# A change to a kernel

A Trainium2 kernel in raw Bass. Each change is traced through the code before it is run; then its result is given, and at the end why.

## The inputs

The reference program's inputs, by name, type and shape:

~~~text
L0_attn_x: float32 [2, 1024, 128]
L0_attn_qkv_w: float32 [384, 128]
L0_attn_qkv_b: float32 [384]
L0_attn_out_w: float32 [128, 128]
L0_attn_out_b: float32 [128]
L0_ffn_ln1_weight: float32 [128]
L0_ffn_ln1_bias: float32 [128]
L0_ffn_ln2_weight: float32 [128]
L0_ffn_ln2_bias: float32 [128]
L0_ffn_qkv_weight: float32 [256, 128]
L0_ffn_proj_weight: float32 [128, 128]
L0_ffn_router_weight: float32 [128, 8]
L0_ffn_moe_w1: float32 [8, 128, 512]
L0_ffn_moe_w2: float32 [8, 512, 128]
~~~

## The kernel

This version passes the check below. Parts that the changes do not touch are left out, as marked.

~~~python
from contextlib import ExitStack
import concourse.bass as bass
from concourse import mybir
F32 = mybir.dt.float32
BF16 = mybir.dt.bfloat16
U32 = mybir.dt.uint32
ALU = mybir.AluOpType
ACT = mybir.ActivationFunctionType
AX = mybir.AxisListType
P = 128
S = 2
N = 1024
D = 128
H = 16
DH = D // H
NB = N // P
NT = S * NB
# ... lines 18 to 24 left out
SCALE = float(DH) ** -0.5
# ... lines 26 to 29 left out
K_MAX = ROW_MAX
K_EXP = ROW_MAX + PARTS
SLOTS = 4
# ... lines 33 to 35 left out
V_BANK = (2, 7, 6, 0)
TURN_BANK = (4, 5, 3, 4)
W_BANK, LATE_BANK, LAST_BANK = 3, 1, 2
TC = 4
UNITS_C = H // 2
UNITS = NT // TC * UNITS_C
# ... lines 42 to 49 left out
SMALL = 3
EXPERTS = 8
TOP = 2
CAP = 640
CT = CAP // P
F = 512
FT = F // P
KV = 8
# ... lines 58 to 69 stand in the diff
 STATS2, ROOT2, X2, T2, LOGITS, LESS_MAX, EXP_LOGITS, ROUTE_A, ROUTE_B, RANK, SLOT, SCATTER0, SCATTER1, SCATTER2,
 SCATTER3, FOLD) = range(33)
STAGES = FOLD + 1
ENTRIES = (PROJECT, T1, QKV_MM, ATT_T, PROJECT2, T2, LOGITS, RANK, FOLD)
FIRST_AT = {RECIP_A: 3, RECIP_B: 4, TURN: 5, PROJECT: 6, HID: 6, STATS0: 6, ROOT0: 7, X1: 7, L1: 9, T1: 10, QKV_MM: 11,
# ... lines 75 to 154 left out
def body(nc, t):
    with ExitStack() as ctx:
        def sb(name, shape, dt=F32):
            return ctx.enter_context(nc.sbuf_tensor(name, shape, dt))
        def sem(name):
            return ctx.enter_context(nc.semaphore(name))
        ps = ctx.enter_context(nc.psum_tensor("ps", [P, 8, 512], F32))
        x_tok, ident = sb("x_tok", [P, NT, D]), sb("ident", [P, P])
# ... lines 163 to 170 left out
        before, ones = sb("before", [P, P], BF16), sb("ones", [P, P], BF16)
        expert_rank, expert_base = sb("expert_rank", [P, TC * EXPERTS]), sb("expert_base", [P, TC * EXPERTS])
        to_row = sb("to_row", [P, TOP, NT])
        zeros, blank = sb("zeros", [P, 8 * D]), sb("blank", [P, CT, XW])
# ... lines 175 to 186 left out
        slope_eye = sb("slope_eye", [P, H, P], BF16)
        v_unit = sb("v_unit", [P, SLOTS, NB, 4, 32])
# ... lines 189 to 194 left out
        qkv = sb("qkv", [P, NT, QKV])
        x_t = qkv[:, 0:8, :].rearrange("p a n -> p (a n)")
        proj = qkv[:, 8:12, :].rearrange("p (b a) n -> p b (a n)", b=2)
        rest = qkv[:, 12:16, :].rearrange("p (b a) n -> p b (a n)", b=2)
        got = qkv
# ... lines 200 to 205 stand in the diff
        l1 = sb("l1", [P, 2, TC, D])
        prod_mix = sb("prod_mix", [P, 2, TC, 2, D])
        prod, mix = prod_mix[:, 0], prod_mix[:, 1]
        less, weighed = (a.rearrange("p b t d -> p (b t d)")[:, 0:2 * D].rearrange("p (b d) -> p b d", b=2)
                         for a in (mix, prod))
        row_of = [sb(f"row_of{k}", [P, NT, XW]) for k in range(TOP)]
        stats = sb("stats", [P, 2, TC, 6])
        mv = [sb(f"mv{i}", [P, NT, 2]) for i in range(3)]
        last_stats = sb("last_stats", [P, NT, 6])
        var_eps = [sb(f"var_eps{i}", [P, NT]) for i in range(4)]
        rstd = [sb(f"rstd{i}", [P, NT]) for i in range(4)]
        shift, normed_var = sb("shift", [P, NT]), sb("normed_var", [P, NT])
# ... lines 218 to 225 left out
        top = [sb(f"top{k}", [P, TC]) for k in range(TOP)]
        hots = sb("hots", [P, TOP, TC * EXPERTS])
# ... lines 228 to 241 left out
        y_out = [prod_mix[:, u].rearrange("p b t d -> p (b t d)")[:, 0:CAP].rearrange("p (a d) -> p a d", a=CT)
                 for u in range(2)]
        columns = [sb(f"columns{u}", [P, CT, 2]) for u in range(2)]
        y_to = [sb(f"y_to{u}", [P, CT], U32) for u in range(2)]
        ld_w, ld_bias, ld_const, ld_slopes = sem("ld_w"), sem("ld_bias"), sem("ld_const"), sem("ld_slopes")
        ld_x = [sem(f"ld_x{g}") for g in range(NT // 4)]
        w_turned, w_kept = sem("w_turned"), sem("w_kept")
        x_turned, x_kept = sem("x_turned"), [sem(f"x_kept{g}") for g in range(NT // 4)]
# ... lines 250 to 268 left out
        small_loaded, expert_w_loaded, filled = sem("small_loaded"), sem("expert_w_loaded"), sem("filled")
# ... lines 270 to 284 left out
        scattered = sem("scattered")
        w_loaded = [sem(f"w_loaded{u}") for u in range(2)]
        x_loaded = [sem(f"x_loaded{u}") for u in range(2)]
        e_turned, e_kept = sem("e_turned"), sem("e_kept")
# ... lines 289 to 300 stand in the diff
            return SPANS[c][1]
        def tiles(c):
            return range(SPANS[c][0], SPANS[c][0] + width(c))
        def chunk(c):
# ... lines 305 to 328 left out
        def first_copies(y, e):
            c, half = piece(y)[1:]
            rows = slice(DH * head_of(0, e), DH * head_of(0, e) + DH)
            for i in range(PARTS):
                to = slice(PARTS * DH * i, PARTS * DH * (i + 1))
                if c == 0:
                    yield (q_stacks[to, 0, HALF * e:HALF * (e + 1)],
                           parts[rows, y, i, :].unsqueeze(1).broadcast_to([DH, PARTS, HALF]))
                else:
                    yield k_stacks[to, 0, e, HALF * half:HALF * (half + 1)], parts[rows, y, :, :]
        def fetch_group(eng, g):
# ... lines 340 to 345 stand in the diff
            body(0, 0)
            with eng.Fori(0, (E_ - 4) // 2) as turn:
                for u in (1, 2):
                    body(turn * 2 + u, u % 2)
            for e in range(E_ - 3, E_):
                body(e, e % 2)
        def has(e, ahead):
            return not isinstance(e, int) or e + ahead < E_
        @block.sync
        def _(sp):
            for g in range(NT // 4):
                s, blk = 4 * g // NB, 4 * g % NB
                sp.dma_start(x_tok[:, 4 * g:4 * g + 4, :], t["x"][s, blk * P:(blk + 4) * P, :].rearrange(
                    "(a p) d -> p a d", p=P)).then_inc(ld_x[g], 16)
                if g == 1:
                    with nc.allow_non_contiguous_dma(reason="one value per partition"):
                        for c in range(2):
                            sp.dma_start(bias_qk[:, c:c + 1], t["qkv_b"].rearrange("(h c d) -> c h d", c=3, d=DH)[c]
                                         .unsqueeze(2)).then_inc(ld_columns, 16)
            sp.dma_start(bias_all[:].rearrange("p h c d -> p (h c d)"),
                         t["qkv_b"].partition_broadcast(P)).then_inc(ld_bias, 16)
            def first_stack(y):
                sp.wait_ge(q3_ready, y + 1)
                for out, src in first_copies(y, 1):
                    sp.dma_start(out, src).then_inc(loaded_direct, 16)
# ... lines 371 to 419 left out
            def load_heads(c, first, last):
# ... lines 421 to 423 left out
                rows = slice(P // n * first, P // n * last)
# ... lines 425 to 436 left out
            for b in range(3):
                sp.wait_ge(parts_saved[b], SAVED[b])
# ... lines 439 to 441 left out
            for m in range(UNITS):
# ... lines 443 to 445 left out
                if m + 3 < UNITS:
                    if m > 0:
                        sp.wait_ge(ring_full, EXP_PLACE[m - 1, NB - 1, 1] + 1)
                    if m + 3 == UNITS_C:
                        sp.wait_ge(parts_saved[3], SAVED[3])
                    if m + 3 == 2 * UNITS_C:
                        sp.wait_ge(rest_saved, 16 * sum(1 if piece(y)[1] else PARTS for y in range(4, 8)))
# ... lines 453 to 461 left out
            def load_w(e, u):
                one = bass.ds(e, 1)
                sp.dma_start(w1[u][:], t["w1"][one].rearrange("o h f -> (o h) f")).then_inc(w_loaded[u], 16)
                sp.dma_start(w2[u][:], t["w2"][one].rearrange("o (a p) h -> p (o a) h", p=P)).then_inc(w_loaded[u], 16)
            def load_x(e, u):
                sp.dma_start(x_in[u], xd.rearrange("(e a p) w -> e p a w", a=CT, p=P)[bass.ds(e, 1)]
                             .rearrange("o p a w -> (o p) a w")).then_inc(x_loaded[u], 16)
            sp.wait_ge(scattered, 16 * TOP * NT)
            load_x(0, 0)
            load_x(1, 1)
            def body(e, u):
                if has(e, 2):
                    sp.wait_ge(e_kept, e + 1)
                    load_x(e + 2, u)
                    sp.wait_ge(y_full, e + 1)
# ... lines 477 to 485 stand in the diff
                    sp.wait_ge(normed_rest, g - 3)
                sp.dma_start(t["out"][lo // NB, lo % NB * P:(lo % NB + hi - lo) * P, :].rearrange("(a p) d -> p a d", p=P),
                             x_tok[:, lo:hi, :]).then_inc(written, 16)
            sp.wait_ge(written, 16 * len(LAST_GROUPS))
        @block.gpsimd
        def _(pool):
            pool.dma_start(distance[:], t["c_distance"]).then_inc(ld_const, 16)
            pool.dma_start(slope_eye[:, 0:4, :], t["c_slope_eye"][0:4].rearrange("h p n -> p h n")).then_inc(ld_const, 16)
# ... lines 494 to 498 left out
            pool.memset(v_unit[:, :, :, 0:2, :], 0.0).then_inc(v_zeros, 1)
# ... lines 500 to 502 left out
            for k in range(SLOTS):
                r = k % 2
                pool.memset(v_unit[:, k, :, 0:2, 16 + DH * r:16 + DH * (r + 1)], 1.0).then_inc(v_ones, 1)
# ... lines 506 to 556 left out
            def fetch(m):
# ... lines 558 to 561 left out
                if m == 4:
                    pool.wait_ge(late_row, 16)
                    pool.wait_ge(x_turned, NT // 4)
                    pool.tensor_tensor(x_tok[:], x_tok[:], out_b[:].unsqueeze(1).broadcast_to([P, NT, D]),
                                       ALU.add).then_inc(b_added, 1)
                if m == 0:
# ... lines 568 to 570 left out
                    pool.memset(zeros[:], 0.0).then_inc(late_set, 1)
                    pool.memset(blank[:], 0.0).then_inc(late_set, 1)
                    pool.wait_ge(late_set, 2)
                    pool.memset(blank[:, :, TO:TO + 1], float(TOP * NT * P)).then_inc(late_set, 1)
# ... lines 575 to 583 left out
                if m == 12:
                    pool.wait_ge(late_kept, 6)
                    pool.memset(mean_of[:], 1.0 / D).then_inc(fold_ready, 1)
                    pool.tensor_copy(ln1_rows[:], ln[:, 1:2].broadcast_to([D, P])).then_inc(fold_ready, 1)
                    pool.tensor_copy(ln2_rows[:], ln[:, 3:4].broadcast_to([D, P])).then_inc(fold_ready, 1)
                    pool.tensor_scalar(wq_fold, wq_t[:], ln[:, 0:1], None, ALU.mult).then_inc(fold_ready, 1)
                    pool.tensor_scalar(router_fold[:], router[:], ln[:, 2:3], None, ALU.mult).then_inc(fold_ready, 1)
# ... lines 591 to 601 left out
                if 4 <= m < 4 + EXPERTS:
                    e = m - 4
                    pool.dma_start(xd[e * CAP:(e + 1) * CAP, :].rearrange("(p a) w -> p (a w)", p=P),
                                   blank[:].rearrange("p a w -> p (a w)")).then_inc(filled, 16)
                i, rows = m - 4 - EXPERTS, 8 * P
# ... lines 607 to 612 stand in the diff
                    for k in range(SLOTS):
                        r = k % 2
                        pool.memset(v_unit[:, k, :, 2:4, 16 + DH * r:16 + DH * (r + 1)], 1.0).then_inc(v_ones, 1)
                    pool.wait_ge(v_ones, 2 * SLOTS)
                if m == UNITS_C:
                    pool.wait_ge(small_loaded, 16 * SMALL_DMAS)
                    for k in range(TOP):
                        pool.tensor_copy(row_of[k][:, :, TO], to_row[:, k, :]).then_inc(rows_ready, 1)
            def inverse_root(i, src, c):
# ... lines 622 to 624 left out
                pool.tensor_scalar(var_eps[i][:, chunk(c)], mv[src][:, chunk(c), 1], EPS, None,
                                   ALU.add).then_inc(var_raised[i], 1)
                pool.wait_ge(var_raised[i], c + 1)
                pool.tensor_tensor(rstd[i][:, chunk(c)], var_eps[i][:, chunk(c)], minus_half[:, 0:width(c)],
                                   ALU.pow).then_inc(rstd_ready[i], 1)
            def root_of_normed(c):
                mine = (slice(None), chunk(c))
                for k in range(2):
                    pool.wait_ge(rstd_ready[0] if k == 0 else unit_var, c + 1)
                    pool.tensor_tensor(normed_var[mine], mv[0][:, chunk(c), 1] if k == 0 else normed_var[mine],
                                       rstd[0][mine], ALU.mult).then_inc(unit_var if k == 0 else normed_var_ready, 1)
                pool.wait_ge(normed_var_ready, c + 1)
                pool.tensor_scalar(var_eps[1][mine], normed_var[mine], EPS, None, ALU.add).then_inc(var_raised[1], 1)
                pool.wait_ge(var_raised[1], c + 1)
                pool.tensor_tensor(rstd[1][mine], var_eps[1][mine], minus_half[:, 0:width(c)], ALU.pow).then_inc(rstd_ready[1], 1)
            def root_of_both(c):
                mine = (slice(None), chunk(c))
                pool.wait_ge(var_ready[0], c + 1)
                pool.tensor_scalar(var_eps[1][mine], mv[0][:, chunk(c), 1], 1.0 + EPS, EPS * EPS, ALU.mult,
                                   ALU.add).then_inc(var_raised[1], 1)
# ... lines 645 to 647 left out
            def late(stage, c):
                b = c % 2
                if stage == TURN and c < SMALL:
                    pool.wait_ge(den_inverse, inverses_by(c))
                    pool.tensor_tensor(turned[:, b, :].rearrange("p (q n) -> p q n", q=2), heads[:, b, :, 0, :],
                                       heads[:, b, :, 1, :], ALU.mult).then_inc(heads_kept, 1)
                if stage == HID and c < SMALL:
                    pool.wait_ge(ring_read, LATE_PLACE[PROJECT, c] + 1)
                    pool.tensor_tensor(hid[:, b].rearrange("p a d -> p (a d)"),
                                       rows_of(x_tok, c), moved[:, b, :],
                                       ALU.add).then_inc(hid_ready, 1)
# ... lines 659 to 664 left out
                if stage == X1 and c < SMALL:
                    pool.wait_ge(rstd_ready[0], c + 1)
                    for j, a in enumerate(tiles(c)):
                        last = pool.tensor_scalar(x_tok[:, a, :], hid[:, b, j, :], mv[0][:, a, 0:1], rstd[0][:, a:a + 1],
# ... lines 669 to 678 left out
                if stage == X2:
                    if c < PER_S:
                        pool.wait_ge(rstd_ready[2], c + 1)
                        for j, a in enumerate(tiles(c)):
                            last = pool.tensor_scalar(row_of[0][:, a, 0:D], hid[:, b, j, :], mv[1][:, a, 0:1],
                                                      rstd[2][:, a:a + 1], ALU.subtract, ALU.mult)
                        last.then_inc(x2_ready, 1)
                    pool.wait_ge(x2_ready, c + 1)
                    pool.tensor_copy(row_of[1][:, chunk(c), 0:D], row_of[0][:, chunk(c), 0:D]).then_inc(rows_ready, 1)
                    pool.wait_ge(hid2_ready, c + 1)
                    pool.tensor_tensor(rows_of(x_tok, c),
                                       rows_of(x_tok, c),
                                       hid[:, b, 0:width(c)].rearrange("p a d -> p (a d)"), ALU.add).then_inc(base_ready, 1)
                if SCATTER0 <= stage <= SCATTER3:
                    if stage == SCATTER0:
                        if c == 0:
                            pool.wait_ge(filled, 16 * FILLS)
                        pool.wait_ge(rows_ready, TOP + c + 1)
                        pool.wait_ge(slots_ready, c + 1)
                    first = (stage - SCATTER0) * SCATTERS
                    for i in range(first, first + SCATTERS):
                        k, j = i // width(c), i % width(c)
                        pool.indirect_dma_start(
                            out=xd, out_offset=bass.IndirectOffsetOnAxis(ap=slot_u[c][:, k, j:j + 1], axis=0),
                            in_=row_of[k][:, tiles(c)[j], :], in_offset=None, bounds_check=E_ * CAP - 1,
                            oob_is_err=False).then_inc(scattered, 16)
# ... lines 705 to 709 left out
            pool.dma_start(slope_eye[:, 4:H, :], t["c_slope_eye"][4:H].rearrange("h p n -> p h n")).then_inc(ld_slopes, 16)
# ... lines 711 to 722 left out
                    late(stage, c)
                if m + 2 < UNITS:
                    split_max(m + 2)
            for stage, c in TAIL:
# ... lines 727 to 735 stand in the diff
                        in_=y_out[u][:, a, :], in_offset=None, bounds_check=TOP * NT * P - 1,
                        oob_is_err=False).then_inc(y_sent[u], 16)
            for e in range(E_):
                body(e, e % 2)
        @block.tensor
        def _(pe):
            def turn_tokens(g):
                pe.wait_ge(ld_x[g], 16)
                for j in range(4):
                    mm = pe.transpose(ps[:, TURN_BANK[g], j * P:(j + 1) * P], x_tok[:, 4 * g + j, :], ident[:])
                mm.then_inc(x_turned, 1)
# ... lines 747 to 751 left out
            def project_v(g):
                for j in range(4):
                    tile = 4 * g + j
                    mm = pe.matmul(ps[:, V_BANK[g], j * P:(j + 1) * P], x_t[:, tile * P:(tile + 1) * P], w_t[:, 2, :],
                                   start=True, stop=True)
                mm.then_inc(v_ready, 1)
            pe.wait_ge(ld_w, 32)
            for a in range(3):
                mm = pe.transpose(ps[:, W_BANK, a * P:(a + 1) * P], w_nat[:, a, :], ident[:])
            mm.then_inc(w_turned, 1)
# ... lines 762 to 797 left out
            def scores(out, lhs, rhs, m, e, at):
                mm = pe.matmul(out, lhs, rhs, start=True, stop=at is None)
                if at is not None:
                    mm = pe.matmul(out[:, at:at + P], slope_eye[:, head_of(m, e), :], distance[:], start=False, stop=True)
                return mm
            def max_half(m, i, h):
# ... lines 804 to 807 left out
                mm = scores(max_pair(k)[:, h, :], q_stacks[0:K_MAX, m % SLOTS, P * i:P * (i + 1)],
# ... lines 809 to 834 left out
            def exp_half(m, j, e):
                n, per = N // heads_in(m), heads_in(m) // 2
                out, at = ring_bank(EXP_PLACE[m, j, e]), P * (j - first_block(m))
                for i in range(per):
                    mm = scores(out[:, n * i:n * (i + 1)], keys(m, per * e + i)[0:K_EXP, P * j:P * (j + 1)],
                                queries(m, per * e + i)[0:K_EXP], m, per * e + i, at if 0 <= at < n else None)
                mm.then_inc(ring_full, 1)
            def values(m, group, half):
                for j in range(GROUP * group, GROUP * (group + 1)):
# ... lines 844 to 851 left out
                    for c in range(4):
                        mm = pe.matmul(ps_o[32 * c:32 * c + 32, :], v_unit[:, m % SLOTS, j, c * heads_in(m) // 4, :],
# ... lines 854 to 857 left out
            def late(stage, c):
# ... lines 859 to 895 left out
                if stage == ATT_T:
                    if c < PER_S:
                        mm = pe.matmul(ring_bank(n), wv_t[:], turned[:, b, :], start=True, stop=True)
                    else:
                        pe.wait_ge(att_ready, c - PER_S + 1)
                        out = ring_bank(n)
                        for j in range(w):
                            mm = pe.transpose(out[:, j * P:(j + 1) * P], l1[:, b, j, :], ident[:])
                if stage == PROJECT2:
                    pe.wait_ge(ring_read, reads_by(LATE_PLACE[ATT_T, c]) + 1)
                    out = ring_bank(n)
                    for j in range(w):
                        mm = pe.matmul(out[:, j * P:(j + 1) * P], turned[:, b, j * P:(j + 1) * P], wp_t[:],
                                       start=True, stop=True)
                if stage == T2:
# ... lines 911 to 915 left out
                    for j, a in enumerate(tiles(c)):
                        mm = pe.transpose(out[:, j * P:(j + 1) * P],
                                          row_of[0][:, a, 0:D] if c < PER_S else hid[:, b, j, :], ident[:])
                if stage == LOGITS:
# ... lines 920 to 928 left out
                    for j in range(w):
                        mm = pe.matmul(out[:, j * EXPERTS:(j + 1) * EXPERTS], turned[:, b, j * P:(j + 1) * P],
                                       router[:] if c < PER_S else router_fold[:], start=True, stop=True)
                if stage == RANK:
                    pe.wait_ge(hot_ready, c + 1)
                    out = ring_bank(n)[:, 0:w * EXPERTS]
                    mm = pe.matmul(out, before[:], hot_any[:, chunk(c), :].rearrange("p a e -> p (a e)"),
                                   start=True, stop=False)
                    for j, a in enumerate(tiles(c)[:-1]):
                        mm = pe.matmul(out[:, (j + 1) * EXPERTS:], ones[:],
                                       hot_any[:, a, :].unsqueeze(1).broadcast_to([P, w - 1 - j, EXPERTS]),
                                       start=False, stop=(c == 0 and j == w - 2))
                    if c > 0:
                        pe.wait_ge(seen_ready, c)
                        mm = pe.matmul(out, ones[:], seen[:, c % 2].unsqueeze(1).broadcast_to([P, w, EXPERTS]),
# ... lines 944 to 989 left out
            def turn_x(e, u):
                pe.wait_ge(x_loaded[u], (e // 2 + 1) * 16 if isinstance(e, int) else (e - u) * 8 + 16)
                if not (isinstance(e, int) and e < 1):
                    pe.wait_ge(e_kept, e)
                for a in range(CT):
                    mm = pe.transpose(ps[:, a // 4, (a % 4) * P:(a % 4 + 1) * P], x_in[u][:, a, 0:D], ident[:])
                mm.then_inc(e_turned, 1)
            def up(e, u):
                pe.wait_ge(e_kept, e + 1)
                if not (isinstance(e, int) and e < 2):
                    pe.wait_ge(w_loaded[u], e // 2 * 32 if isinstance(e, int) else (e - u) * 16)
                for f in range(FT):
                    if not (isinstance(e, int) and e == 0 and f < 2):
                        pe.wait_ge(h_kept, e * FT + (f - 1))
                    for h in range(2):
                        mm = pe.matmul(ps[:, 2 + 2 * (f % 2) + h, 0:CAP // 2], w1[u][:, f * P:(f + 1) * P],
                                       x_in_t[u][:, h * CAP // 2:(h + 1) * CAP // 2], start=True, stop=True)
                    mm.then_inc(h_full, 1)
            def down(e, u):
                if not (isinstance(e, int) and e < 1):
                    pe.wait_ge(y_kept, e)
                for f in range(FT):
                    pe.wait_ge(h_kept, e * FT + (f + 1))
                    for a in range(CT):
                        mm = pe.matmul(ps[:, 6 + a // 4, (a % 4) * P:(a % 4 + 1) * P],
                                       act_t[u][:, f, a * P:(a + 1) * P], w2[u][:, f, :],
                                       start=(f == 0 and a % 4 == 0), stop=(f == FT - 1 and a in (3, CT - 1)))
                mm.then_inc(y_full, 1)
            pe.wait_ge(expert_w_loaded, 16 * WEIGHT_DMAS)
            pe.wait_ge(slots_ready, BANDS)
            turn_x(0, 0)
# ... lines 1021 to 1027 stand in the diff
                                       start=(f == 0), stop=(f == FT - 1))
                    mm.then_inc(tile_full, 1)
            def body(e, u):
                if has(e, 1):
                    turn_x(e + 1, 1 - u)
                if isinstance(e, int) and e == E_ - 1:
                    down_last(e, u)
                    return
                down(e, u)
# ... lines 1037 to 1042 stand in the diff
            act.dma_start(w_nat[:], t["qkv_w"].rearrange("(a p) d -> p a d", p=P)).then_inc(ld_w, 16)
            act.wait_ge(x_turned, 1)
            act.copy(x_t[:, 0:512], ps[:, TURN_BANK[0], :]).then_inc(x_kept[0], 1)
            def project(y):
                c, b = piece(y)[1], y % 2
# ... lines 1048 to 1051 left out
                act.activation(out, ps[:, PIECE_BANK[y], :], ACT.Identity,
                               bias=(bias_q_scaled[:, 0:1] if c == 0 else bias_qk[:, 1:2]),
                               scale=(SCALE if c == 0 else 1.0)).then_inc(qf_ready, 1)
# ... lines 1055 to 1058 left out
            def save(y):
                s, c, half = piece(y)
                cols = slice(half * 512, (half + 1) * 512)
                if c == 0:
                    for b, ready in enumerate((q1_ready, q2_ready, q3_ready)):
# ... lines 1064 to 1112 left out
            def late(stage, c):
                b, w = c % 2, width(c)
                if stage == L1 and c < SMALL:
                    act.wait_ge(x1_ready, c + 1)
                    act.wait_ge(rstd_ready[1], c + 1)
                    for j, a in enumerate(tiles(c)):
                        last = act.activation(l1[:, b, j, :], x_tok[:, a, :], ACT.Identity, scale=rstd[1][:, a:a + 1])
# ... lines 1120 to 1139 left out
                if stage == T1 and c < SMALL:
                    if c == 0:
                        act.wait_ge(small_loaded, 16 * SMALL_DMAS)
                    act.activation(turned[:, b, 0:w * P], bank, ACT.Identity, bias=ln[:, 1:2],
                                   scale=ln[:, 0:1]).then_inc(ring_read, 1)
# ... lines 1145 to 1157 left out
                if stage == T2 and c < PER_S:
                    act.activation(turned[:, b, 0:w * P], bank, ACT.Identity, bias=ln[:, 3:4],
                                   scale=ln[:, 2:3]).then_inc(ring_read, 1)
# ... lines 1161 to 1180 left out
            def body(e, u):
                for f in range(FT):
                    act.wait_ge(h_full, e * FT + (f + 1))
                    if not (isinstance(e, int) and e < 2) and f == 0:
                        act.wait_ge(y_full, e - 1)
                    act.activation(act_t[u][:, f, :].rearrange("p (h n) -> p h n", h=2),
                                   ps[:, 2 + 2 * (f % 2):4 + 2 * (f % 2), 0:CAP // 2],
                                   ACT.Gelu).then_inc(h_kept, 1)
            body(0, 0)
            body(1, 1)
            with act.Fori(0, (E_ - 2) // 2) as turn:
# ... lines 1192 to 1201 stand in the diff
                    act.wait_ge(last_var, g + 1)
                    act.activation(var_eps[3][:, lo:hi], mv[2][:, lo:hi, 1], ACT.Sqrt,
                                   bias=eps_column[:, 0:1]).then_inc(last_root, 1)
                if g > 0:
# ... lines 1206 to 1212 stand in the diff
        def _(dve):
            dve.wait_ge(w_turned, 1)
            for c in range(3):
                dve.tensor_copy(w_t[:, c, :].rearrange("p (h d) -> p h d", h=H),
                                ps[:, W_BANK, 0:3 * D].rearrange("p (h c d) -> p c h d", h=H, c=3)[:, c]
# ... lines 1218 to 1223 left out
            dve.tensor_scalar(bias_q_scaled[:], bias_qk[:, 0:1], SCALE, None, ALU.mult).then_inc(bq_ready, 1)
# ... lines 1225 to 1235 left out
            def keep_v(g):
                s, blk = g // 2, 4 * (g % 2)
                dve.wait_ge(v_ready, g + 1)
                for a in range(4):
                    last = dve.tensor_tensor(
# ... lines 1241 to 1243 left out
                last.then_inc(v_kept, 1)
# ... lines 1245 to 1264 left out
            def done(ins):
                n[0] += 1
                ins.then_inc(chain, 1)
                dve.wait_ge(chain, n[0])
            def norm_stats(i, src, c):
                for j in range(width(c)):
                    last = dve.bn_stats(stats[:, i, j, :], src[:, j, :])
                done(last)
                for j, a in enumerate(tiles(c)):
                    last = dve.bn_aggr(mv[i][:, a, :], stats[:, i, j, :])
# ... lines 1275 to 1299 left out
            def late(stage, c):
# ... lines 1301 to 1322 left out
                if stage == X1 and c >= SMALL:
                    dve.wait_ge(rstd_ready[0], c + 1)
                    for j, a in enumerate(tiles(c)):
                        last = dve.tensor_scalar(x_tok[:, a, :], hid[:, b, j, :], mv[0][:, a, 0:1], rstd[0][:, a:a + 1],
                                                 ALU.subtract, ALU.mult)
                    last.then_inc(x1_ready, 1)
                if stage == SCORE and c == PER_S:
                    dve.wait_ge(ring_read, reads_by(LATE_PLACE[QKV_MM, c]) + entries(QKV_MM, c))
                    for pos in range(2):
                        for r in range(2):
                            last = dve.tensor_tensor(query_head(prod[:, 0:w], pos, r), head_cols(c, 1, DH * r),
# ... lines 1334 to 1395 left out
                if stage == X2 and c >= PER_S:
                    dve.wait_ge(rstd_ready[2], c + 1)
                    for j, a in enumerate(tiles(c)):
                        last = dve.tensor_scalar(row_of[0][:, a, 0:D], hid[:, b, j, :], mv[1][:, a, 0:1],
# ... lines 1400 to 1449 left out
                if stage == SLOT:
# ... lines 1451 to 1464 left out
                    dve.tensor_scalar(slot_u[c][:], slot_f[:, :, 0:w], float(EXPERTS * CAP), None,
                                      ALU.add).then_inc(slots_ready, 1)
                    if c < LAST:
# ... lines 1468 to 1470 left out
                        else:
                            dve.tensor_tensor(seen[:, (c + 1) % 2], seen[:, c % 2], newly[:], ALU.add).then_inc(seen_ready, 1)
# ... lines 1473 to 1485 left out
            def keep_x(e, u):
                dve.wait_ge(e_turned, e + 1)
                if not (isinstance(e, int) and e < 2):
                    dve.wait_ge(h_full, e * FT - FT)
                    dve.wait_ge(y_kept, e - 1)
                dve.tensor_copy(columns[u][:], x_in[u][:, :, TO:XW])
                dve.tensor_scalar(x_in_t[u], ps[:, 0:2, :].rearrange("p a n -> p (a n)")[:, 0:CAP],
                                  ln[:, 2:3], ln[:, 3:4], ALU.mult, ALU.add).then_inc(e_kept, 1)
            def keep_y(e, u):
                dve.wait_ge(y_full, e + 1)
                if not (isinstance(e, int) and e < 2):
                    dve.wait_ge(y_sent[u], (e - u) * (16 * CT // 2))
                dve.wait_ge(e_kept, e + 1)
                dve.tensor_copy(y_to[u][:], columns[u][:, :, 0])
                for a in range(CT):
                    last = dve.tensor_scalar(y_out[u][:, a, :], ps[:, 6 + a // 4, (a % 4) * P:(a % 4 + 1) * P],
                                             columns[u][:, a, 1:2], None, ALU.mult)
                last.then_inc(y_kept, 1)
            keep_x(0, 0)
            keep_x(1, 1)
            keep_y(0, 0)
            keep_x(2, 0)
            keep_y(1, 1)
            keep_x(3, 1)
            with dve.Fori(0, (E_ - 4) // 2) as turn:
# ... lines 1511 to 1536 stand in the diff
                    last.then_inc(last_var, 1)
                if g > 0:
                    lo, hi = LAST_GROUPS[g - 1]
                    dve.wait_ge(last_root, g)
                    done(dve.reciprocal(rstd[3][:, lo:hi], var_eps[3][:, lo:hi]))
                    dve.scalar_tensor_tensor(out=shift[:, lo:hi], in0=mv[2][:, lo:hi, 0], scalar=-1.0,
                                             in1=rstd[3][:, lo:hi], op0=ALU.mult, op1=ALU.mult).then_inc(last_scale, 1)
# ... lines 1544 to 1550 stand in the diff
    def bf16_bits(a):
        return (np.asarray(a, np.float32).view(np.uint32) >> 16).astype(np.uint16)
    n = np.arange(N)
    lo, hi = n % P, n // P * P
    slope = 0.5 ** np.arange(H)
# ... lines 1556 to 1558 left out
    alibi_q = np.concatenate([mine, mine, mine * lo])
    alibi_k = slope[:, None, None] * np.concatenate([sign * (hi - P * np.arange(NB)[:, None]), sign * lo, -sign])[None]
    eye = np.eye(P)
    distance = -np.abs(np.arange(P)[:, None] - np.arange(P)[None, :])
    rows, cols = np.arange(P)[:, None], np.arange(P)[None, :]
    experts_ = np.arange(EXPERTS)
    return {
# ... lines 1566 to 1568 left out
        "c_minus": bf16_bits(-np.ones((PARTS, N))),
        "c_slope_eye": bf16_bits(slope[:, None, None] * eye[None]),
        "c_distance": bf16_bits(distance),
        "c_before": bf16_bits(rows < cols),
        "c_experts": np.stack([np.tile(EXPERTS - experts_, TC),
                               np.tile(CAP * experts_ - EXPERTS * CAP, TC)]).astype(np.float32),
        "c_to_row": (TOP * (P * np.arange(NT)[None, None, :] + np.arange(P)[:, None, None])
                     + np.arange(TOP)[None, :, None]).astype(np.float32),
    }
def program(nc, t):
    t["q_dram"] = nc.dram_tensor("q_dram", [S, H, PARTS, DH, N], BF16).ap()
    t["k_dram"] = nc.dram_tensor("k_dram", [S, H, DH, PARTS, N], BF16).ap()
    t["out_dram"] = nc.dram_tensor("out_dram", [PAIRS, 2 * DH, 8, QUARTER], F32).ap()
# ... lines 1582 to 1587 stand in the diff
    "L0_attn_out_b": "out_b", "L0_ffn_ln1_weight": "ln1_w", "L0_ffn_ln1_bias": "ln1_b",
    "L0_ffn_ln2_weight": "ln2_w", "L0_ffn_ln2_bias": "ln2_b", "L0_ffn_qkv_weight": "qkv_w2",
    "L0_ffn_proj_weight": "proj_w", "L0_ffn_router_weight": "router", "L0_ffn_moe_w1": "w1", "L0_ffn_moe_w2": "w2",
}
def kernel(**inputs):
# ... lines 1593 to 1598 left out
    for short, value in {**named, **constants()}.items():
        a = _np.ascontiguousarray(value)
        arrays[f"in_{short}"] = a
        ap = nc.dram_tensor(f"in_{short}", a.shape, mybir.dt.from_np(a.dtype), kind="ExternalInput").ap()
        t[short] = ap.bitcast(BF16) if a.dtype == _np.uint16 else ap
    t["out"] = nc.dram_tensor("out_0", [S, N, D], F32, kind="ExternalOutput").ap()
    program(nc, t)
    return _run(nc, [arrays], core_ids=[0]).results[0]["out_0"]
~~~

## The check

Each version is built for the chip and then run in the instruction-level simulator with its race detector on. The run must end, and the outputs must be finite and agree with the reference within bounds. A version can fail by a data race, a semaphore race, a deadlock, NaN or inf, wrong values, a read of memory that it has not written, or a refusal by the build. The simulator fills memory that was never written with NaN and refuses most reads of bytes that still belong to an earlier tile.

## Change 1, to the kernel above

~~~diff
--- before.py
+++ after.py
@@ -58,12 +58,15 @@
 QKV = 256
 EPS = 1e-5
 LAST_BANKS = (6, 7, 2, 3, 4)
+SUM_BANKS = (0, 1, 5, 2, 3, 4)
+APART = {13: 6, 15: 7}
+WARM = 12
 XW = D + 2
 TO = D
 WEIGHT = D + 1
 SMALL_DMAS = 9
 WEIGHT_DMAS = 4
-FILLS = EXPERTS + TOP * NT // 8
+FILLS = EXPERTS + (TOP + 2) * NT // 8
 SCATTERS = 2
 LAST_GROUPS = ((0, 2), (2, 4), (4, 8), (8, 12), (12, 14), (14, 16))
 (RECIP_A, RECIP_B, TURN, PROJECT, HID, STATS0, ROOT0, X1, L1, T1, QKV_MM, SCORE, EXP2, MIX, ATT_T, PROJECT2, HID2,
@@ -200,6 +203,8 @@
         means = qkv[:, NT - 2:NT, :].rearrange("p a n -> p (a n)")[:, 0:QKV + EXPERTS]
         heads = sb("heads", [P, 2, 2, 2, QUARTER])
         proj_rest = heads[:].rearrange("p b q k n -> p (b q) (k n)")
+        got_two = (heads[:].rearrange("p b q k n -> p (b q k n)").rearrange("p (a d) -> p a d", a=NT),
+                   v_unit[:, 2:4, :, :, :].rearrange("p k n e d -> p (k n e d)").rearrange("p (a d) -> p a d", a=NT))
         turned = sb("turned", [P, 2, TC * P])
         moved = sb("moved", [P, 2, TC * P])
         hid = sb("hid", [P, 2, TC, D])
@@ -289,12 +294,15 @@
         h_full, h_kept = sem("h_full"), sem("h_kept")
         y_full, y_kept = sem("y_full"), sem("y_kept")
         tile_full, tile_kept = sem("tile_full"), sem("tile_kept")
-        y_sent = [sem(f"y_sent{u}") for u in range(2)]
+        y_sent, two_sent = [sem(f"y_sent{u}") for u in range(2)], [sem(f"two_sent{u}") for u in range(2)]
+        row_kept, rows_named, early_sums, summed = sem("row_kept"), sem("rows_named"), sem("early_sums"), sem("summed")
+        fetched_seventh = [sem(f"fetched_seventh{q}") for q in range(2)]
         fetched = [sem(f"fetched{g}") for g in range(len(LAST_GROUPS))]
-        sums_ready, last_var, last_root, last_scale = sem("sums_ready"), sem("last_var"), sem("last_root"), sem("last_scale")
+        fetched_last = [sem(f"fetched_last{g}") for g in range(len(LAST_GROUPS))]
+        last_var, last_root, last_scale = sem("last_var"), sem("last_root"), sem("last_scale")
         normed, normed_rest, written = sem("normed"), sem("normed_rest"), sem("written")
         q_dram, k_dram, out_dram, max_dram = t["q_dram"], t["k_dram"], t["out_dram"], t["max_dram"]
-        xd, yt = t["xd"], t["yt"]
+        xd, yt, y_two = t["xd"], t["yt"], t["y_two"]
         E_ = EXPERTS
         block = ctx.enter_context(nc.Block())
         def width(c):
@@ -340,6 +348,15 @@
             lo, hi = LAST_GROUPS[g]
             eng.dma_start(got[:, lo:hi, :], yt.rearrange("(a p k) d -> p a (k d)", p=P, k=TOP)[:, lo:hi, :]
                           ).then_inc(fetched[g], 16)
+        def fetch_last(eng, g):
+            lo, hi = LAST_GROUPS[g]
+            eng.dma_start(got_two[1][:, lo:hi, :], y_two[1].rearrange("(a p) d -> p a d", p=P)[:, lo:hi, :]
+                          ).then_inc(fetched_last[g], 16)
+        def sum_of(a):
+            if a in APART:
+                return ps[:, APART[a], 0:P]
+            g = max(g for g, (lo, hi) in enumerate(LAST_GROUPS) if lo <= a)
+            return ps[:, SUM_BANKS[g], (a - LAST_GROUPS[g][0]) * P:(a - LAST_GROUPS[g][0] + 1) * P]
         def shared(g):
             return LAST_GROUPS[g][1] - LAST_GROUPS[g][0] < TC and g > 1
         def each_expert(eng, body):
@@ -477,9 +494,17 @@
                     load_w(e + 2, u)
             each_expert(sp, body)
             for u in range(2):
-                sp.wait_ge(y_sent[u], 16 * CT * E_ // 2)
+                sp.wait_ge(y_sent[u], 16 * CT * (E_ // 2 - 1))
+            for g in range(len(LAST_GROUPS)):
+                fetch_group(sp, g)
+            sp.wait_ge(two_sent[0], 16 * CT)
+            for q in range(2):
+                sp.dma_start(got_two[0][:, 8 * q:8 * q + 8, :],
+                             y_two[0].rearrange("(a p) d -> p a d", p=P)[:, 8 * q:8 * q + 8, :]
+                             ).then_inc(fetched_seventh[q], 16)
+            sp.wait_ge(two_sent[1], 16 * CT)
             for g in range(0, len(LAST_GROUPS), 2):
-                fetch_group(sp, g)
+                fetch_last(sp, g)
             for g, (lo, hi) in enumerate(LAST_GROUPS):
                 sp.wait_ge(normed, g + 1)
                 if shared(g):
@@ -607,6 +632,9 @@
                 if 0 <= i < TOP * NT * P // rows:
                     pool.dma_start(yt[i * rows:(i + 1) * rows, :].rearrange("(p a) d -> p (a d)", p=P),
                                    zeros[:]).then_inc(filled, 16)
+                if 0 <= i < 2 * NT * P // rows:
+                    pool.dma_start(y_two[i // 2].rearrange("(i p a) d -> i p (a d)", p=P, a=8)[i % 2],
+                                   zeros[:]).then_inc(filled, 16)
                 if m == UNITS_C + 1:
                     pool.memset(v_unit[:, :, :, 2:4, :], 0.0).then_inc(v_zeros, 1)
                     pool.wait_ge(v_zeros, 4)
@@ -727,9 +755,17 @@
                 late(stage, c)
             def body(e, u):
                 for a in range(CT):
-                    if e == E_ - 1:
-                        pool.wait_ge(tile_kept, a + 1)
-                    elif a == 0:
+                    if e >= E_ - 2:
+                        k = e - (E_ - 2)
+                        if a == 0:
+                            pool.wait_ge(rows_named, k + 1)
+                        pool.wait_ge(row_kept if k == 0 else tile_kept, a + 1)
+                        pool.indirect_dma_start(
+                            out=y_two[k], out_offset=bass.IndirectOffsetOnAxis(ap=y_to[u][:, a:a + 1], axis=0),
+                            in_=y_out[u][:, a, :], in_offset=None, bounds_check=NT * P - 1,
+                            oob_is_err=False).then_inc(two_sent[k], 16)
+                        continue
+                    if a == 0:
                         pool.wait_ge(y_kept, e + 1)
                     pool.indirect_dma_start(
                         out=yt, out_offset=bass.IndirectOffsetOnAxis(ap=y_to[u][:, a:a + 1], axis=0),
@@ -1021,7 +1057,7 @@
             up(0, 0)
             def down_last(e, u):
                 pe.wait_ge(h_kept, e * FT + FT)
-                pe.wait_ge(y_kept, e)
+                pe.wait_ge(row_kept, CT)
                 for a in range(CT):
                     for f in range(FT):
                         mm = pe.matmul(ps[:, LAST_BANKS[a], 0:P], act_t[u][:, f, a * P:(a + 1) * P], w2[u][:, f, :],
@@ -1037,6 +1073,32 @@
                 if has(e, 1):
                     up(e + 1, 1 - u)
             each_expert(pe, body)
+            def starts(a):
+                return a in APART or a in [lo for lo, hi in LAST_GROUPS]
+            def base_into_sum(a):
+                pe.matmul(sum_of(a), ident[:], x_tok[:, a, :], start=starts(a), stop=False)
+            def seventh_into_sum(a):
+                pe.matmul(sum_of(a), ident[:], got_two[0][:, a, :], start=False, stop=False)
+            for g, (lo, hi) in enumerate(LAST_GROUPS):
+                pe.wait_ge(early_sums, TOP * g + TOP)
+                if g == 3:
+                    pe.wait_ge(tile_kept, CT)
+                for a in range(lo, min(hi, NT - 1)):
+                    base_into_sum(a)
+            for a in range(NT - 1):
+                if a % 8 == 0:
+                    pe.wait_ge(fetched_seventh[a // 8], 16)
+                seventh_into_sum(a)
+            for i in range(WARM):
+                pe.matmul(ps[:, APART[NT - 1], :], ones[:], slope_eye[:, 0:4, :].rearrange("p h n -> p (h n)"),
+                          start=True, stop=True)
+            base_into_sum(NT - 1)
+            seventh_into_sum(NT - 1)
+            for g, (lo, hi) in enumerate(LAST_GROUPS):
+                pe.wait_ge(fetched_last[g], 16)
+                for a in range(lo, hi):
+                    mm = pe.matmul(sum_of(a), ident[:], got_two[1][:, a, :], start=False, stop=(a in APART or a + 1 in APART or a == hi - 1))
+                mm.then_inc(summed, 1)
         @block.scalar
         def _(act):
             act.dma_start(ident[:], t["c_ident"]).then_inc(ld_w, 16)
@@ -1192,10 +1254,15 @@
                 for u in range(2):
                     body(turn * 2 + (2 + u), u)
             act.activation(root_of_eps[:], eps_column[:], ACT.Sqrt)
-            for u in range(2):
-                act.wait_ge(y_sent[u], 16 * CT * E_ // 2)
+            act.wait_ge(y_sent[1], 16 * CT * (E_ // 2 - 1))
+            act.wait_ge(e_kept, E_)
+            for a in range(CT):
+                act.wait_ge(tile_full, a + 1)
+                act.activation(y_out[1][:, a, :], ps[:, LAST_BANKS[a], 0:P], ACT.Identity,
+                               scale=columns[1][:, a, 1:2]).then_inc(tile_kept, 1)
+            act.wait_ge(two_sent[1], 16 * CT)
             for g in range(1, len(LAST_GROUPS), 2):
-                fetch_group(act, g)
+                fetch_last(act, g)
             for g in range(len(LAST_GROUPS) + 1):
                 if g < len(LAST_GROUPS):
                     lo, hi = LAST_GROUPS[g]
@@ -1206,7 +1273,7 @@
                     lo, hi = LAST_GROUPS[g - 1]
                     act.wait_ge(last_scale, g)
                     for a in range(lo, hi - shared(g - 1)):
-                        last = act.activation(x_tok[:, a, :], x_tok[:, a, :], ACT.Identity,
+                        last = act.activation(x_tok[:, a, :], sum_of(a), ACT.Identity,
                                               bias=shift[:, a:a + 1], scale=rstd[3][:, a:a + 1])
                     last.then_inc(normed, 1)
         @block.vector
@@ -1511,26 +1578,29 @@
                 for u in range(2):
                     keep_y(turn * 2 + (2 + u), u)
                     keep_x(turn * 2 + (4 + u), u)
-            keep_y(E_ - 2, 0)
-            e, u = E_ - 1, 1
-            dve.wait_ge(y_sent[u], (e - u) * (16 * CT // 2))
-            dve.wait_ge(e_kept, e + 1)
-            dve.tensor_copy(y_to[u][:], columns[u][:, :, 0])
-            for a in range(CT):
-                dve.wait_ge(tile_full, a + 1)
-                dve.tensor_scalar(y_out[u][:, a, :], ps[:, LAST_BANKS[a], 0:P], columns[u][:, a, 1:2], None,
-                                  ALU.mult).then_inc(tile_kept, 1)
+            for k, e in enumerate((E_ - 2, E_ - 1)):
+                dve.wait_ge(y_sent[k], 16 * CT * (E_ // 2 - 1))
+                dve.wait_ge(e_kept, e + 1)
+                done(dve.tensor_copy(y_to[k][:], columns[k][:, :, 0]))
+                dve.tensor_scalar(y_to[k][:], y_to[k][:], 1, None, ALU.logical_shift_right).then_inc(rows_named, 1)
+                if k == 0:
+                    dve.wait_ge(y_full, e + 1)
+                    for a in range(CT):
+                        dve.tensor_scalar(y_out[0][:, a, :], ps[:, 6 + a // 4, (a % 4) * P:(a % 4 + 1) * P],
+                                          columns[0][:, a, 1:2], None, ALU.mult).then_inc(row_kept, 1)
             dve.wait_ge(base_ready, BANDS)
+            for g, (lo, hi) in enumerate(LAST_GROUPS):
+                dve.wait_ge(fetched[g], 16)
+                for k in range(TOP):
+                    dve.tensor_tensor(x_tok[:, lo:hi, :], x_tok[:, lo:hi, :], got[:, lo:hi, k * D:(k + 1) * D],
+                                      ALU.add).then_inc(early_sums, 1)
+                    dve.wait_ge(early_sums, TOP * g + k + 1)
             for g in range(len(LAST_GROUPS) + 1):
                 if g < len(LAST_GROUPS):
                     lo, hi = LAST_GROUPS[g]
-                    dve.wait_ge(fetched[g], 16)
-                    for k in range(TOP):
-                        dve.tensor_tensor(x_tok[:, lo:hi, :], x_tok[:, lo:hi, :], got[:, lo:hi, k * D:(k + 1) * D],
-                                          ALU.add).then_inc(sums_ready, 1)
-                        dve.wait_ge(sums_ready, TOP * g + k + 1)
+                    dve.wait_ge(summed, g + 1)
                     for a in range(lo, hi):
-                        last = dve.bn_stats(last_stats[:, a, :], x_tok[:, a, :])
+                        last = dve.bn_stats(last_stats[:, a, :], sum_of(a))
                     done(last)
                     for a in range(lo, hi):
                         last = dve.bn_aggr(mv[2][:, a, :], last_stats[:, a, :])
@@ -1544,7 +1614,7 @@
                     if shared(g - 1):
                         dve.wait_ge(last_var, g)
                         a = hi - 1
-                        dve.tensor_scalar(x_tok[:, a, :], x_tok[:, a, :], mv[2][:, a, 0:1], rstd[3][:, a:a + 1],
+                        dve.tensor_scalar(x_tok[:, a, :], sum_of(a), mv[2][:, a, 0:1], rstd[3][:, a:a + 1],
                                           ALU.subtract, ALU.mult).then_inc(normed_rest, 1)
 def constants():
     import numpy as np
@@ -1582,6 +1652,7 @@
     t["max_dram"] = nc.dram_tensor("max_dram", [2, P, TURN_COLS], BF16).ap()
     t["xd"] = nc.dram_tensor("xd", [EXPERTS * CAP, XW], F32).ap()
     t["yt"] = nc.dram_tensor("yt", [TOP * NT * P, D], F32).ap()
+    t["y_two"] = [nc.dram_tensor(f"y_two{k}", [NT * P, D], F32).ap() for k in range(2)]
     body(nc, t)
 NAMES = {
     "L0_attn_x": "x", "L0_attn_qkv_w": "qkv_w", "L0_attn_qkv_b": "qkv_b", "L0_attn_out_w": "out_w",
~~~

### Trace

1. Hunks in order.
- Constants: `SUM_BANKS`, `APART` (tile 13 to bank 6, tile 15 to bank 7), `WARM`; `FILLS` goes from 12 to 16.
- `got_two`: views of `heads` and `v_unit[:, 2:4]`.
- New semaphores; `sums_ready` removed; `y_two`.
- `fetch_last`, `sum_of`.
- SP: lower `y_sent` waits, all `fetch_group`, `got_two[0]` loads, even `fetch_last`.
- Pool: zero fill of `y_two`.
- Pool: experts 6 and 7 scatter into `y_two`.
- PE: `down_last` waits on `row_kept`.
- PE: sums into PSUM.
- ACT: evacuates expert 7, odd `fetch_last`.
- ACT: normalises from `sum_of`.
- DVE: new tail, shift of `y_to`, early sums, `bn_stats` from PSUM.
- DVE: shared tile from `sum_of`.
- DRAM `y_two`.

2. Shapes. `v_unit[:, 2:4]` holds 2·8·4·32 = 2048 floats, so 16 tiles of 128. `heads` holds 8·QUARTER, and `out_dram` with 8 quarters over N suggests 256, giving 2048; the definition of QUARTER is left out. No SBUF is added.

3. Fills. `i = m - 12`; `yt` takes 4096/1024 = 4 DMAs, `y_two` takes 2·2048/1024 = 4, with `i // 2` in 0..1 and `i % 2` in 0..1. The total 8 + 4 + 4 = 16 equals `8 + 4·16 // 8`. `filled` at 256 precedes the first scatter, and so every later access of `y_two`.

4. `y_sent` counts. Experts 0..5 increment: three per slot, 3·5·16 = 240 = `16 * CT * 3`. `keep_y(4, 0)` needs 4·40 = 160 and `keep_y(5, 1)` 160, both reached. SP's 240 on both slots means all `yt` writes landed before `fetch_group`. Rows of experts 6 and 7 in `yt` stay zero and arrive through `y_two`.

5. Row numbers. `c_to_row` is `TOP*(P*a + p) + k`; a shift right by 1 gives the token `P*a + p`, matching `"(a p) d -> p a d"`. The blank row 4096 becomes 2048, above `bounds_check` 2047, and is dropped. Uniqueness within one expert holds if a token's two choices differ; the routing lines are left out. `done(...)` orders the copy before the shift. Whether the builder accepts the immediate 1 for a uint32 shift, the Trainium skill does not say; its page "DVE: scalar operands, raw-bit mode, write accounting and state across instructions" states only that raw-bit shifts are exact.

6. Write-after-read on `y_to` and `y_out`. DVE waits `y_sent[k] >= 240` before rewriting `y_to[k]`, and ACT waits `y_sent[1] >= 240` before `y_out[1]`. ACT reads `columns[1]` after `e_kept >= 8`, the increment that `keep_y` already relies on for `columns`. Pool reads `y_to[k]` after `rows_named >= k + 1` and `y_out` after `row_kept` or `tile_kept >= a + 1`. These close.

7. `down_last`. It writes banks 6, 7, 2, 3, 4. DVE's reads of banks 6 and 7 for expert 6 end at `row_kept = 5`, and ACT's Gelu reads end at `h_kept = 32`; both are awaited. The removed `y_kept >= 7` could no longer be met, since `y_kept` now ends at 6. `down(6, 0)` needs 6, which is reached. With `has(e, 2)` SP needs `y_full` up to 6 only.

8. Can the first sums collide with ACT's evacuation? Groups 0, 1, 2 use banks 0, 1, 5; ACT reads 6, 7, 2, 3, 4. Banks 0 and 1 were last read by `keep_x(7)`, covered by `pe.wait_ge(e_kept, 8)` in `up(7)`. Bank 5 was last read by the Gelu with f = 3, covered by `h_kept >= 32`. At g = 3, `pe.wait_ge(tile_kept, CT)` precedes banks 2, 3, 4, 6 and the warm-up on bank 7. No bank is shared while in use.

9. Accumulation flags. Bank 0 takes tiles 0–1, bank 1 tiles 2–3, bank 5 tiles 4–7, bank 2 tiles 8–11, bank 3 tile 12, bank 6 tile 13, bank 4 tile 14, bank 7 tile 15. `starts` is true for 0, 2, 4, 8, 12, 14, 13, 15: the first matmul in each bank. The Trainium skill, "PSUM — Partial Sum Buffer", states that `first_mm` clears the bits of the whole bank and that later groups on disjoint columns then overwrite. So tiles 1, 3, 5–7 and 9–11 overwrite, and later matmuls add. The warm-up runs on bank 7 before `base_into_sum(15)` with `start=True`, which overwrites columns 0..127. The stops fall on 1, 3, 7, 11, 12 (through `a + 1 in APART`), 13, 14, 15: once per bank, last.

10. Operands. The warm-up multiplies `ones` [128,128] bf16 by `slope_eye[:, 0:4]` flattened to 512 bf16, into one full fp32 bank. Both are written earlier, and PE itself consumed them in the attention and routing phases. The identity matmuls are fp32 on both sides, as `ident` and `x_tok` are declared. `bn_stats`, `activation` and `tensor_scalar` each take one PSUM tensor input.

11. `x_tok` order. DVE adds `got` after `fetched[g]`, with a self-wait per addition. PE reads group g after `early_sums >= 2g + 2`; tile 15 is read after the wait for 12. ACT rewrites `x_tok` after `last_scale`, which follows `summed`. All base matmuls precede the first `summed` matmul, and matmuls complete in program order by the same PSUM page. The fetch into `got` moves earlier: it aliases `qkv`, and the aliases of `x_in`, `x_in_t`, `act_t`, `w1`, `w2` are left out. Experts 6 and 7 may still run at that point. The printed aliases `x_t`, `proj`, `rest`, `means` belong to earlier phases.

12. `got_two` writes. `got_two[0]` (`heads`) is loaded after `two_sent[0] = 80`, while expert 7 may still be in `down_last`. `got_two[1]` is loaded after `two_sent[1] = 80`, which follows `tile_kept = 5` and so all expert matmuls. Whether an expert buffer aliases `heads` lies in lines left out. Each load has its own semaphore at 16.

13. Do ACT and DVE read one bank together in the final loop? DVE runs `bn_stats` of group g, then increments `last_scale` for group g−1. ACT then reads the banks of g−1 while DVE moves to g+1, which has other banks. `shared` holds for g = 4, 5: ACT reads tile 12 (bank 3) while DVE reads tile 13 (bank 6); ACT reads 14 (bank 4) while DVE reads 15 (bank 7). ACT's read follows `bn_stats` of its group through `done`, `last_var`, `last_root`, `last_scale`. PE writes groups above g while DVE reads g; banks 3 and 6 both belong to group 4, released together at `summed = 5`. The banks stay apart.

14. Liveness. DVE k = 0 needs `y_full >= 7` from `down(6)`, and k = 1 needs `e_kept >= 8`, raised in the loop's last turn. `early_sums` needs `fetched`, which needs only `y_sent = 240`. Pool's expert 7 needs `tile_kept` from ACT, which needs `tile_full` from PE, which needs `row_kept`. ACT's `fetch_last` needs `two_sent[1]`, which needs only its own earlier `tile_kept`. PE's `fetched_last` comes from SP and ACT before either waits on `normed` or `last_var`. No cycle forms.

15. Weighing. No printed line gives a certain fault. The sum is base plus `yt` rows plus experts 6 and 7, as before. The open risks are the unseen aliases under `qkv` and `heads`, and the builder's treatment of the shift immediate. The riskiest printed access is the reuse of banks 2, 3, 4, 6, 7 for sums, closed by `pe.wait_ge(tile_kept, CT)` at g = 3. The version is expected to pass.

Verdict before the run: it passes the check (chance of passing: 69 in 100).

### Result

The version passed the check. It also gave the right result on a Trainium2 chip.

## Why change 1 passed

A near version failed with a data race:

~~~text
PsumBankConflict: PSUM bank conflict (core 0): DVE READ(ps) and the earlier PE WRITE(ps) both use PSUM bank 0, partitions 0-31, and nothing orders them: the earlier instruction is PE instruction #3177 and engine DVE is only synchronized with PE instructions through #3176.
Prior Instruction I-5910 :  PE Matmult wait:S[fetched_last1]>=16 out=[dt.float32@ps_set+256:[[4096, 128], [1, 128]]] in=[dt.float32@v_unit_set+2304:[[4096, 128], [1, 128]], dt.float32@ident_set:[[128, 128], [1, 128]]] start_tensor_calc=False stop_tensor_calc=False tile_size=(128, 128) tile_position=(0, 0) 
[cut]
~~~

From that version to this one (the hunks that bear on the fault; one other is left out):

~~~diff
--- before.py
+++ after.py
@@ -59,5 +59,6 @@
 EPS = 1e-5
 LAST_BANKS = (6, 7, 2, 3, 4)
-SUM_BANKS = (0, 1, 5, 6)
+SUM_BANKS = (0, 1, 5, 2, 3, 4)
+APART = {13: 6, 15: 7}
 WARM = 12
 XW = D + 2
@@ -353,5 +354,8 @@
                           ).then_inc(fetched_last[g], 16)
         def sum_of(a):
-            return ps[:, SUM_BANKS[a // 4], (a % 4) * P:(a % 4 + 1) * P]
+            if a in APART:
+                return ps[:, APART[a], 0:P]
+            g = max(g for g, (lo, hi) in enumerate(LAST_GROUPS) if lo <= a)
+            return ps[:, SUM_BANKS[g], (a - LAST_GROUPS[g][0]) * P:(a - LAST_GROUPS[g][0] + 1) * P]
         def shared(g):
             return LAST_GROUPS[g][1] - LAST_GROUPS[g][0] < TC and g > 1
~~~

The rule comes from the Trainium skill, "PSUM — Partial Sum Buffer": two engines on one bank × quadrant at once collide, even on disjoint columns. The message applies the same rule.

The exposed place is the final loop. After `mm.then_inc(summed, 1)` for group g, PE goes on to group g+1 while DVE, behind `dve.wait_ge(summed, g + 1)`, reads `sum_of(a)` of group g. PE's only wait there is `fetched_last`, so only the bank layout separates them. `SUM_BANKS = (0, 1, 5, 2, 3, 4)`, indexed by group in `sum_of`, gives each group its own bank.

The near version used `SUM_BANKS[a // 4]`, so groups (0, 2) and (2, 4) shared bank 0. I-5910 waits on `fetched_last1`, writes `ps_set+256` and reads `v_unit_set+2304` = 2·1024 + 2·128. That is tile 2 of `got_two[1]`, the first matmul after `summed` reaches 1. DVE was synchronized only through #3176, so #3177 was unordered. Between its waits for `summed` ≥ 1 and `summed` ≥ 2, DVE reads PSUM only in the `bn_stats` of group 0, so that is the read. By that page the chip raises `PSUM_COLLISION` and can return wrong data where the two accesses overlap in time; no chip run of that version is shown.

`APART` applies the same rule to the groups with `shared(g)`: ACT reads tiles 12 and 14 (banks 3, 4) while DVE reads 13 and 15 (banks 6, 7). No run of a version with group banks but without `APART` is shown.

The trace in hindsight. Step 13 decided it, "PE writes groups above g while DVE reads g", resting on step 9's bank map. Step 15 named a different riskiest access, closed by `pe.wait_ge(tile_kept, CT)`; the near version broke on banks shared between groups.

Step 14 is false in saying `two_sent[1]` "needs only its own earlier `tile_kept`". Pool also waits for `rows_named` ≥ 2 and, earlier, `row_kept` ≥ 5, both raised by DVE. No cycle follows. Step 5 is false in saying that the page it cites states only that raw-bit shifts are exact: the page also says that in that mode an immediate is a raw 32-bit pattern, and that shift amounts saturate.

Step 2 guessed QUARTER = 256, and steps 11 and 12 rested on left-out aliases of `qkv` and `heads`. The pass and the correct chip result settle these, and the uint32 shift doubt of step 5.

To carry over. When a change moves sums into PSUM and PE releases them group by group through a semaphore, map every tile to its bank. Check that no bank read after one release is still written by a later group or read by a second engine at the same time; disjoint columns do not separate them.
